# A change to a kernel

A Trainium2 kernel in raw Bass. Each change is traced through the code before it is run; then its result is given, and at the end why.

## The inputs

From the reference program:

~~~python
kernel_name = 'mk_xattn_ffn_d2_seqx_r4_91e8bc'
~~~

The reference program's inputs, by name, type and shape:

~~~text
x: float32 [4, 512, 512]
ctx_1024: float32 [4, 512, 256]
L0_xattn_in_proj_w: float32 [512, 256]
L0_xattn_conv_w: float32 [512, 1, 4]
L0_xattn_conv_b: float32 [512]
L0_xattn_x_proj_w: float32 [48, 512]
L0_xattn_dt_proj_w: float32 [512, 16]
L0_xattn_dt_proj_b: float32 [512]
L0_xattn_A_log: float32 [512, 16]
L0_xattn_D: float32 [512]
L0_ffn_Wr: float32 [512, 32]
L0_ffn_Wg: float32 [32, 512, 352]
L0_ffn_Wu: float32 [32, 512, 352]
L0_ffn_Wd: float32 [32, 352, 512]
L0_ffn_Wsg: float32 [512, 1408]
L0_ffn_Wsu: float32 [512, 1408]
L0_ffn_Wsd: float32 [1408, 512]
L0_ffn_Wse: float32 [512, 1]
L1_xattn_Wq: float32 [512, 512]
L1_xattn_bq: float32 [512]
L1_xattn_Wk: float32 [256, 512]
L1_xattn_bk: float32 [512]
L1_xattn_Wv: float32 [256, 512]
L1_xattn_bv: float32 [512]
L1_xattn_Wkv_dca: float32 [256, 1024]
L1_xattn_bkv_dca: float32 [1024]
L1_xattn_qn_w: float32 [32]
L1_xattn_qn_b: float32 [32]
L1_xattn_kn_w: float32 [32]
L1_xattn_kn_b: float32 [32]
L1_xattn_kn_dca_w: float32 [32]
L1_xattn_kn_dca_b: float32 [32]
L1_xattn_Wo: float32 [512, 512]
L1_xattn_bo: float32 [512]
L1_ffn_router_w: float32 [512, 32]
L1_ffn_router_bias: float32 [32]
L1_ffn_w_gate: float32 [32, 512, 256]
L1_ffn_w_up: float32 [32, 512, 256]
L1_ffn_w_down: float32 [32, 256, 512]
L1_ffn_sw_gate: float32 [512, 512]
L1_ffn_sw_up: float32 [512, 512]
L1_ffn_sw_down: float32 [512, 512]
~~~

## The kernel

This version passes the check below. Parts that the changes do not touch are left out, as marked.

~~~python
from contextlib import ExitStack
import numpy as np
import concourse.bass as bass
from concourse import mybir
F32 = mybir.dt.float32
BF16 = mybir.dt.bfloat16
I32 = mybir.dt.int32
ALU = mybir.AluOpType
ACT = mybir.ActivationFunctionType
AX_X = mybir.AxisListType.X
P = 128
B, S, H = 4, 512, 512
T = B * S
NT = T // P
TB = S // P
KH = H // P
# ... lines 17 to 19 left out
NST, RK, CONV = 16, 16, 4
XD = RK + 2 * NST
E = 32
F0, FS0, CAP, K0 = 352, 1408, 64, 4
# ... lines 24 to 32 left out
XW = H + 32
# ... lines 34 to 71 left out
    c["ident"] = pl.sb("ident", [P, P])
# ... lines 73 to 106 left out
def mamba_stage(nc, pl0, c, I, D, x):
    with ExitStack() as ctx:
# ... lines 109 to 132 left out
        gate = pl.sb("gate", [P, TB, S])
# ... lines 134 to 139 left out
        ve = pl.sb("ve", [P, NT])
        rs = pl.sb("rs", [P, NT])
# ... lines 142 to 145 left out
        sem = {n: pl.sem0("m_" + n) for n in (
            "win", "weights", "xin", "ctxin", "pad", "aexp", "aneg", "diag", "inproj", "xpadc", "conv", "u", "xproj",
            "xdc", "bcout", "bcin0", "bcin1", "bcin2", "bcin3", "dtmm", "abs", "relu", "exp", "onep", "corr", "ln",
            "soft", "dt", "du", "dA", "dBu", "scan", "hc", "dterm", "sum", "stats", "ve", "rs", "nb", "gate", "yz",
            "tr", "xadd", "zfill", "tap", "tapped")}
        bcin = [sem[f"bcin{q}"] for q in range(RING)]
        n_zero = NSLOT0 // P
        flat = "p t s -> p (t s)"
# ... lines 154 to 157 left out
        with nc.Block() as block:
            @block.sync
            def _(sp):
# ... lines 161 to 175 left out
                sp.dma_start(w_in[:, :, :], I["in_projT"].rearrange("(k p) n -> p k n", p=P)).then_inc(sem["win"], 16)
# ... lines 177 to 198 left out
            def _(pool):
                def fill(i):
                    wide = bc(c["zeros"][:, :], 1, H // P)
                    if i <= (T + P) // P:
                        r = T + i * P
                        pool.dma_start(D["x0"][r:r + P, :].rearrange("p (c z) -> p c z", z=P), wide).then_inc(sem["zfill"], 16)
                    else:
                        r = (i - (T + P) // P - 1) * P
                        pool.dma_start(D["xs0"][r:r + P, 0:H].rearrange("p (c z) -> p c z", z=P), wide).then_inc(sem["zfill"], 16)
                        pool.dma_start(D["xs0"][r:r + P, H:], c["zeros"][:, 0:XW - H]).then_inc(sem["zfill"], 16)
                pool.wait_ge(sem["ve"], 1)
                pool.tensor_tensor(rs[:, :], ve[:, :], c["minus_half"][:, 0:NT], ALU.pow).then_inc(sem["rs"], 1)
# ... lines 211 to 225 left out
            def _(act):
# ... lines 227 to 247 left out
                def gates(b):
                    act.wait_ge(sem["nb"], 1)
                    act.wait_ge(sem["rs"], 1)
                    if b > 0:
                        act.wait_ge(sem["tr"], TB * b)
                    for t in range(TB):
                        j = b * TB + t
                        act.activation(gate[:, t, :], x[:, j, :], ACT.Silu, scale=rs[:, j:j + 1],
                                       bias=nb[:, j:j + 1]).then_inc(sem["gate"], 1)
                def rows(b):
                    act.wait_ge(sem["xproj"], b + 1)
                    if b > 0:
                        act.wait_ge(sem["bcout"], 16 * b)
                    act.activation(xd[:, :], ps_w[0:XD, 0, :], ACT.Copy).then_inc(sem["xdc"], 1)
# ... lines 262 to 280 left out
                act.wait_ge(sem["pad"], 1)
# ... lines 282 to 321 left out
            def _(dve):
                dve.memset(xpad[:, :, 0:CONV - 1], 0.0).then_inc(sem["pad"], 1)
# ... lines 324 to 327 left out
                        dve.tensor_scalar(c_diag[:, t, j, :], c["ident"][:, :], conv_w[:, t, j:j + 1], None, ALU.mult)\
                           .then_inc(sem["diag"], 1)
                for t in range(TB):
                    dve.tensor_scalar(d_diag[:, t, :], c["ident"][:, :], d_col[:, t:t + 1], None, ALU.mult)\
# ... lines 332 to 343 left out
                def statistics():
                    dve.wait_ge(sem["xin"], 16)
                    for j in range(NT):
                        dve.bn_stats(st[:, j, :], x[:, j, :]).then_inc(sem["stats"], 1)
                    dve.wait_ge(sem["stats"], NT)
                    for j in range(NT):
                        dve.bn_aggr(mv[:, j, :], st[:, j, :]).then_inc(sem["stats"], 1)
                    dve.wait_ge(sem["stats"], 2 * NT)
                    dve.tensor_scalar(ve[:, :], mv[:, :, 1], LN_EPS, None, ALU.add).then_inc(sem["ve"], 1)
                def offsets():
                    dve.wait_ge(sem["rs"], 1)
# ... lines 355 to 381 left out
                def gated(b):
                    for t in range(TB):
                        dve.wait_ge(sem["gate"], TB * b + t + 1)
                        dve.wait_ge(sem["sum"], 2 * (NST * (b + 1) - 1) + t // HB + 1)
                        dve.tensor_tensor(gate[:, t, :], ps_y[:, t, :], gate[:, t, :], ALU.mult).then_inc(sem["yz"], 1)
                def added(b, ts):
                    for t in ts:
                        dve.wait_ge(sem["tr"], TB * b + t + 1)
# ... lines 390 to 439 left out
            def _(pe):
# ... lines 441 to 465 left out
                def rows(b):
                    pe.wait_ge(sem["u"], TB * (b + 1))
                    for k in range(KH):
                        i = pe.matmul(ps_w[0:XD, 0, :], w_xp[:, k, :], u[:, k, :], start=k == 0, stop=k == KH - 1)
                    i.then_inc(sem["xproj"], 1)
# ... lines 471 to 484 left out
                def turned(b, ls):
                    for lt in ls:
# ... lines 487 to 492 left out
                        i.then_inc(sem["tr"], 1)
# ... lines 494 to 500 left out
                pe.wait_ge(sem["win"], 16)
# ... lines 502 to 504 left out
                pe.wait_ge(sem["pad"], 1)
# ... lines 506 to 535 left out
def select(dve, pause, step, vals, m8, k, W, seg, gt, eq, cnt, cum):
    flat = "p t e -> p (t e)"
# ... lines 538 to 541 left out
    step(dve.tensor_tensor(gt, vals, kth, ALU.is_gt), wait=False)
    step(dve.tensor_tensor(eq, vals, kth, ALU.is_equal))
    step(dve.tensor_reduce(cnt, gt, AX_X, ALU.add), wait=False)
# ... lines 545 to 549 left out
def route_stage(nc, c, I, D, x, L, route, ahead=None, out=None):
    K, FS = (K0, FS0) if L == 0 else (K1, FS1)
    FC = FS // P
    NR = E + 1 if L == 0 else E
# ... lines 554 to 558 left out
    with ExitStack() as ctx:
# ... lines 560 to 563 left out
        wg = sb("wg", [P, KH, FS])
        wu = sb("wu", [P, KH, FS])
        wd = sb("wd", [P, FC, H])
        if L == 0:
            xn, xnT = route["xn"], route["xnT"]
        else:
            xn = sb("xn", [P, NT, XW])
            xnT = sb("xnT", [P, B, KH, S])
# ... lines 572 to 575 left out
        ve = sb("ve", [P, 2, TB])
        rs = sb("rs", [P, 2, TB])
# ... lines 578 to 599 left out
        gate = sb("gate", [P, NT])
# ... lines 601 to 604 left out
        if L == 1:
# ... lines 606 to 620 left out
        ps_t = pl.ps(R + "ps_t", [P, 2, S])
        ps_r = pl.ps(R + "ps_r", [P, 512])
        ps_p = pl.ps(R + "ps_p", [P, 512])
        ps_g = pl.ps(R + "ps_g", [P, 2, S])
        ps_u = pl.ps(R + "ps_u", [P, 2, S])
        ps_l = (ps_r, ps_p)
        lgT = [v[:, :, :].rearrange("p t e -> p (t e)") for v in (pos, sel)]
        sem = {n: pl.sem(R + n) for n in (
            "win", "wrin", "stats", "ve", "rs", "xn", "tr", "xnT", "logits", "lgT", "back", "lg", "centred", "score", "gate",
# ... lines 630 to 637 stand in the diff
            @block.sync
            def _(sp):
# ... lines 640 to 647 stand in the diff
                    def load(dst, src):
                        sp.dma_start(dst, src).then_inc(sem["ahead"], 16)
                        loads[0] += 1
                    for b in range(B):
                        sp.wait_ge(sem["xadd"], 1 + TB * (b + 1))
                        sp.dma_start(D["x0"][b * S:(b + 1) * S, :].rearrange("(t p) h -> p t h", p=P),
                                     x[:, b * TB:(b + 1) * TB, :]).then_inc(sem["xout"], 16)
                        if b == 0:
                            sp.wait_ge(sem["scat"], 16 * NT * K)
                            tile_weights(I, W, 0, load)
                            sp.wait_ge(sem["u"], 1 + FC)
                            load(A["wk"], I["wkv"][:, 0:H].rearrange(tiled, p=P))
                            load(A["bk"], I["bkv"][:, 0:H].to_broadcast([P, H]))
                            load(A["bq"], I["bq"].to_broadcast([P, H]))
                            sp.wait_ge(sem["xout"], 1 + 16)
                            load(A["wkd"], I["wkvd"][:, 0:H].rearrange(tiled, p=P))
                            load(A["wvd"], I["wkvd"][:, H:].rearrange(tiled, p=P))
                        if b == 1:
                            sp.wait_ge(sem["u"], 1 + 2 * FC)
                            load(A["wq"], I["wq"].rearrange(tiled, p=P))
                            sp.wait_ge(sem["xout"], 1 + 32)
                            load(A["bkd"], I["bkvd"][:, 0:H].to_broadcast([P, H]))
                            for k in range(KC):
# ... lines 671 to 676 stand in the diff
                    sp.wait_ge(sem["ahead"], 1 + 16 * loads[0])
                else:
                    sp.dma_start(out[T:T + P, :].rearrange("p (a z) -> p a z", z=P), bc(c["zeros"][:, :], 1, H // P))\
                      .then_inc(sem["xout"], 16)
                    sp.wait_ge(sem["eid"], 1 + 1)
                    sp.dma_start(D["expert"].rearrange("(p a) o -> p (a o)", a=2), tei[:, :]).then_inc(sem["eidout"], 16)
# ... lines 683 to 692 left out
            def _(pool):
                pool.memset(seg[:, :, :], 1.0).then_inc(sem["ones"], 1)
                pool.memset(seg_t[:, :, :], 1.0).then_inc(sem["ones"], 1)
                if L == 1:
                    pool.memset(seg8[:, :, :], 1.0).then_inc(sem["ones"], 1)
                pool.wait_ge(sem["ones"], 1 + 2 + L)
# ... lines 699 to 703 left out
                for b in range(B):
                    pool.wait_ge(sem["ve"], 1 + b + 1)
                    pool.tensor_tensor(rs[:, b % 2, :], ve[:, b % 2, :], c["minus_half"][:, 0:TB], ALU.pow).then_inc(sem["rs"], 1)
# ... lines 707 to 714 left out
            def _(act):
                def turned(b):
                    for t in range(b * TB, (b + 1) * TB):
                        act.wait_ge(sem["tr"], 1 + t + 1)
                        act.activation(xnT[:, b, :, (t % TB) * P:(t % TB + 1) * P],
                                       ps_t[:, t % 2, :].rearrange("p (k s) -> p k s", s=P), ACT.Copy).then_inc(sem["xnT"], 1)
                    act.wait_ge(sem["logits"], 1 + b + 1)
                    if b >= 2:
                        act.wait_ge(sem["back"], 1 + b - 1)
                    act.activation(lgT[b % 2][0:NR, :], ps_l[b % 2][0:NR, :], ACT.Copy).then_inc(sem["lgT"], 1)
                def scores(b):
                    act.wait_ge(sem["back"], 1 + b + 1)
                    back = ps_l[b % 2][:, 0:TB * NR].rearrange("p (t e) -> p t e", e=NR)
                    if L == 0:
                        act.activation(lgs[:, b * TB:(b + 1) * TB, :], back, ACT.Copy).then_inc(sem["lg"], 1)
                    else:
                        act.activation(sc[:, b * TB:(b + 1) * TB, :], back, ACT.Sigmoid).then_inc(sem["lg"], 1)
                def gated(b, f):
# ... lines 733 to 736 left out
                    else:
                        act.wait_ge(sem["h"], 1 + FC * b)
# ... lines 739 to 746 left out
                if L == 0:
                    act.wait_ge(sem["lg"], 1 + B)
                    act.activation(gate[:, :], lgs[:, :, E], ACT.Sigmoid).then_inc(sem["gate"], 1)
                    act.wait_ge(sem["centred"], 1 + 1)
                    act.activation(sc[:, :, :], sc[:, :, :], ACT.Exp).then_inc(sem["score"], 1)
# ... lines 752 to 755 left out
            def _(dve):
# ... lines 757 to 765 left out
                def statistics(b):
                    for j in range(TB):
                        if b > 0:
                            dve.wait_ge(sem["stats"], 1 + 2 * TB * b)
                        dve.bn_stats(st[:, j, :], x[:, b * TB + j, :]).then_inc(sem["stats"], 1)
                    dve.wait_ge(sem["stats"], 1 + 2 * TB * b + TB)
                    for j in range(TB):
                        if b >= 2:
                            dve.wait_ge(sem["xn"], 1 + TB * (b - 1))
                        dve.bn_aggr(mv[:, b % 2, j, :], st[:, j, :]).then_inc(sem["stats"], 1)
                    dve.wait_ge(sem["stats"], 1 + 2 * TB * (b + 1))
                    if b >= 2:
                        dve.wait_ge(sem["rs"], 1 + b - 1)
                    dve.tensor_scalar(ve[:, b % 2, :], mv[:, b % 2, :, 1], LN_EPS, None, ALU.add).then_inc(sem["ve"], 1)
                def normalised(b):
                    dve.wait_ge(sem["rs"], 1 + b + 1)
                    for j in range(TB):
                        t = b * TB + j
                        dve.tensor_scalar(xn[:, t, 0:H], x[:, t, :], mv[:, b % 2, j, 0:1], rs[:, b % 2, j:j + 1],
                                          ALU.subtract, ALU.mult).then_inc(sem["xn"], 1)
                def product(b, f):
                    n = FC * b + f
                    dve.wait_ge(sem["sg"], 1 + n + 1)
                    dve.wait_ge(sem["u"], 1 + n + 1)
                    if f == 0:
                        dve.wait_ge(sem["down"], 1 + TB * b)
                    dve.tensor_tensor(h[:, f, :], ps_u[:, f % 2, :], sg[:, f % 2, :], ALU.mult)\
                       .then_inc(sem["h"], 1)
                def slots_of(b, base1, between=None):
                    bt = slice(b * TB, (b + 1) * TB)
                    slot, weight, kept = few[:, 0, :, :], few[:, 1, :, :], hit[:, :, 0, :]
                    step(dve.tensor_tensor(slot, pos[:, bt, :], bc(base1[:, :], 1, TB), ALU.add))
                    if L == 0:
                        step(dve.scalar_tensor_tensor(out=kept, in0=pos[:, bt, :], scalar=float(CAP),
                                                      in1=sel[:, bt, :], op0=ALU.is_lt, op1=ALU.mult))
                        step(dve.tensor_tensor(weight, sc[:, bt, :], kept, ALU.mult), wait=False)
                        step(dve.tensor_tensor(slot, slot, kept, ALU.mult))
                    else:
                        step(dve.tensor_copy(weight, sc[:, bt, :]), wait=False)
                        step(dve.tensor_tensor(slot, slot, sel[:, bt, :], ALU.mult))
                    pause()
                    for j in range(TB):
                        step(dve.max(k8[:, j, :], slot[:, j, :]), wait=j == TB - 1)
                    if between:
                        between()
                    for j in range(TB):
                        step(dve.tensor_tensor(hit[:, j, :, :], bc(slot[:, j, :], 1, K), bc(k8[:, j, 0:K], 2, E),
                                               ALU.is_equal), wait=j == TB - 1)
                    for j in range(TB):
                        step(dve.tensor_tensor(hit[:, j, :, :], hit[:, j, :, :], bc(weight[:, j, :], 1, K), ALU.mult),
                             wait=j == TB - 1)
                    ks = k8[:, :, 0:K]
                    wsel = xn[:, bt, H:H + K]
                    step(dve.tensor_reduce(wsel, hit[:, :, :, :], AX_X, ALU.add), wait=False)
                    step(dve.tensor_scalar(tk[:, :, :], ks, 1.0, float(SKIP), ALU.is_lt, ALU.mult))
                    step(dve.tensor_tensor(tk[:, :, :], tk[:, :, :], ks, ALU.add))
                    step(dve.tensor_scalar(scat[:, bt, 0:K], tk[:, :, :], -1.0, None, ALU.add), wait=False)
                    dve.tensor_copy(xn[:, bt, H + K:H + 2 * K], ks).then_inc(sem["idx"], 1)
# ... lines 824 to 839 left out
                dve.wait_ge(sem["lg"], 1 + B)
                dve.wait_ge(sem["seg"], 1 + 2 + L)
                dve.wait_ge(sem["iota"], 1 + 1)
                step(dve.tensor_copy(xn[:, :, XU - 1], token_i[:, :]), wait=False)
                if L == 0:
                    step(dve.tensor_reduce(mx[:, :], lgs[:, :, 0:E], AX_X, ALU.max))
                    dve.tensor_tensor(sc[:, :, :], lgs[:, :, 0:E], bc(mx[:, :], 2, E), ALU.subtract)\
                       .then_inc(sem["centred"], 1)
                    dve.wait_ge(sem["score"], 1 + 1)
                    chosen_from = sc
                    product(0, FIRST)
                else:
                    dve.wait_ge(sem["wrin"], 1 + 32)
# ... lines 853 to 889 left out
                if L == 0:
                    base1 = c["slot0"]
                else:
# ... lines 893 to 905 left out
                    step(dve.tensor_scalar(te[:, :], te[:, :], float(E - 1), None, ALU.min))
                    dve.tensor_copy(tei[:, :], te[:, :]).then_inc(sem["eid"], 1)
                    base1 = base
                slots_of(0, base1, lambda: product(0, FIRST + 2))
                if L == 0:
# ... lines 911 to 923 stand in the diff
                        for f in range(FC):
                            product(b, f)
                        add_shared(b)
                else:
                    product(0, 3)
                    add_shared(0)
                    for b in range(1, B):
                        for f in range(2):
                            product(b, f)
                        slots_of(b, base1, lambda: product(b, 2))
                        product(b, 3)
                        add_shared(b)
            @block.tensor
            def _(pe):
                pe.wait_ge(sem["wrin"], 1 + 16 * n_r)
                def turn(b):
                    for t in range(b * TB, (b + 1) * TB):
                        pe.wait_ge(sem["xn"], 1 + t + 1)
                        if t >= 2:
                            pe.wait_ge(sem["xnT"], 1 + t - 1)
                        for k in range(KH):
                            i = pe.transpose(ps_t[:, t % 2, k * P:(k + 1) * P], xn[:, t, k * P:(k + 1) * P], c["ident"][:, :])
                        i.then_inc(sem["tr"], 1)
                def logits(b):
                    pe.wait_ge(sem["xnT"], 1 + TB * (b + 1))
                    if b >= 2:
                        pe.wait_ge(sem["lg"], 1 + b - 1)
                    for k in range(KH):
                        i = pe.matmul(ps_l[b % 2][0:NR, :], wr[:, k, :], xnT[:, b, k, :], start=k == 0, stop=k == KH - 1)
                    i.then_inc(sem["logits"], 1)
                def back(b):
                    pe.wait_ge(sem["lgT"], 1 + b + 1)
# ... lines 956 to 958 left out
                    i.then_inc(sem["back"], 1)
                def chunk(b, f):
                    n = FC * b + f
                    for src, ps, w, taken in (("g", ps_g, wg, "sg"), ("u", ps_u, wu, "h")):
                        pe.wait_ge(sem[taken], 1 + (n - 1 if f >= 2 else FC * b))
# ... lines 964 to 967 left out
                def positions():
                    pe.wait_ge(sem["sel"], 1 + 1)
                    pe.wait_ge(sem["lg"], 1 + B)
                    flat = "p t e -> p (t e)"
                    pe.matmul(ps_p[:, :], c["before_bf"][:, :], selb[:, :, :].rearrange(flat), start=True, stop=False)
                    i = pe.matmul(ps_p[:, :], c["ones_bf"][:, :], earlier[:, :, :].rearrange(flat), start=False, stop=True)
                    if L == 1:
                        i = pe.matmul(ps_r[:, 0:E], c["ones_bf"][:, :], allb[:, :], start=True, stop=True)
                    i.then_inc(sem["pos"], 1)
                def down(b):
                    pe.wait_ge(sem["h"], 1 + FC * (b + 1))
                    for j in range(TB):
                        pe.wait_ge(sem["xadd"], 1 + (TB * b + j - 1 if j >= 2 else TB * b))
                        for f in range(FC):
                            i = pe.matmul(ps_t[:, j % 2, :], h[:, f, j * P:(j + 1) * P], wd[:, f, :],
                                          start=f == 0, stop=f == FC - 1)
                        i.then_inc(sem["down"], 1)
                for b in range(B):
                    turn(b)
                    logits(b)
                    if b > 0:
# ... lines 989 to 1003 stand in the diff
                        chunk(b, f)
                    down(b)
def attention_tiles(pl, xnT, x):
    a = {"xnT": xnT}
    flat = lambda b: xnT[:, b, :, :].rearrange("p k n -> p (k n)")
    a["wk"] = flat(0)[:, 0:KC * H].rearrange("p (k n) -> p k n", k=KC)
    a["bk"] = flat(0)[:, KC * H:KC * H + H]
    a["bq"] = flat(0)[:, KC * H + H:KC * H + 2 * H]
    a["wq"] = xnT[:, 1, :, :]
# ... lines 1013 to 1018 stand in the diff
    a["bkd"] = room[:, 4 * H:5 * H]
    a["ctxd1"] = room[:, 5 * H:5 * H + KC * B * DCA].rearrange("p (k b s) -> p k b s", k=KC, b=B)
    a["mean"] = room[:, 5 * H + 256:5 * H + 256 + KH * NH]
    a["ctxd"] = room[:, 6 * H:7 * H].rearrange("p (k b h s) -> p k b h s", k=KC, b=B, h=HG)
# ... lines 1023 to 1029 left out
def tile_views(tile):
    g = 2 * KH * F0
    return {"wg": tile[:, 0:g].rearrange("p (e k f) -> p e k f", e=2, k=KH),
            "wu": tile[:, g:2 * g].rearrange("p (e k f) -> p e k f", e=2, k=KH),
            "wd": tile[:, 2 * g:2 * g + 6 * H].rearrange("p (e c n) -> p e c n", e=2, c=3)}
def tile_weights(I, W, t, load):
    FR = F0 - 2 * P
    for w in ("wg", "wu"):
        load(W[w].rearrange("p e k f -> p e (k f)"), I[w + "0"][2 * t:2 * t + 2, :, :].rearrange("e (p k) f -> p e (k f)", k=KH))
    for z in range(2):
        load(W["wd"][:, z, 0:2, :], I["wd0"][2 * t + z, 0:2 * P, :].rearrange("(c p) n -> p c n", p=P))
        load(W["wd"][0:FR, z, 2, :], I["wd0"][2 * t + z, 2 * P:F0, :])
def expert_stage0(nc, c, I, D, x, A, first):
    FR = F0 - 2 * P
    TILES = E // 2
    RING = 3
    XR = RING + 1
# ... lines 1047 to 1051 left out
    number = {name: i for i, name in enumerate(n for t in sorted(items) for n in items[t])}
    heads = [("K", 0), ("K", 1), ("K", 2), ("K", 3), ("KD", 0)]
    head_no = {name: i for i, name in enumerate(heads)}
    with ExitStack() as ctx:
        pl = Pools(nc, ctx)
# ... lines 1057 to 1062 stand in the diff
        hT = pl.sb("e0_hT", [P, 2, 3, P])
        yo = pl.sb("e0_yo", [P, RING, H])
        slot_i = pl.sb("e0_sloti", [P, TILES], I32)
        slot1 = pl.sb("e0_slot1", [P, TILES])
        spare_i = pl.sb("e0_sparei", [P, 1], I32)
        spare1 = pl.sb("e0_spare1", [P, 1])
        which = pl.sb("e0_which", [P, 1])
        mine = pl.sb("e0_mine", [P, 2, K0])
        wrow = pl.sb("e0_wrow", [P, RING, 1])
        pad = pl.sb("e0_pad", [P, 2, 1])
# ... lines 1073 to 1079 left out
        wk, bk, wq, bq, kT, kd, dv, hw, hb, one, mix = (A[n] for n in ("wk", "bk", "wq", "bq", "kT0", "kd", "dv", "hw", "hb",
                                                                       "one", "mix"))
        wkd, wvd, bkd, ctxd1, mean, ctxd, kdt, hd, hsq, ctxT = (A[n] for n in ("wkd", "wvd", "bkd", "ctxd1", "mean", "ctxd",
                                                                               "kdt", "hd", "hsq", "ctxT"))
        ps_x = pl.ps("e0_psx", [P, 512])
# ... lines 1085 to 1089 left out
        sem = {n: pl.sem0("e0_" + n) for n in (
            "in0", "in1", "in2", "row0", "row1", "row2", "row3", "hin", "maskin", "tr", "xsT", "g", "u", "sg", "h", "htr", "hT",
            "down", "yo", "out", "preset", "iota", "named", "chosen", "rowed", "dest", "const", "ctxd", "meaned", "centred",
            "full0", "full1", "free0", "free1", "cent", "sq", "var", "rstd", "hn", "scaled", "mixed", "kdm")}
        landed_in = [sem[f"in{q}"] for q in range(RING)]
        row_in = [sem[f"row{q}"] for q in range(XR)]
# ... lines 1096 to 1100 left out
        def landed(eng, name):
            eng.wait_ge(full[number[name] % 2], number[name] // 2 + 1)
        def emptied(ins, name):
            ins.then_inc(free[number[name] % 2], 1)
        def taken(eng, name):
            eng.wait_ge(free[number[name] % 2], number[name] // 2 + 1)
        with nc.Block() as block:
            @block.sync
            def _(sp):
                def rows(t):
                    sp.dma_start(xs[:, t % XR, :], D["xs0"][t * P:(t + 1) * P, :]).then_inc(row_in[t % XR], 16)
                def fetch(t):
                    q = t % RING
                    if t >= RING:
                        sp.wait_ge(sem["down"], t - RING + 1)
                        sp.wait_ge(sem["dest"], t - RING + 1)
# ... lines 1117 to 1123 stand in the diff
                for i in range(HG):
                    sp.dma_start(hw[i * HD:(i + 1) * HD, :], I["headnorm"]).then_inc(sem["hin"], 16)
                sp.wait_ge(sem["const"], 9)
                sp.dma_start(mask_r[ND:, :, :], mask_r[0:ND, :, :]).then_inc(sem["maskin"], 16)
                for t in range(RING, TILES):
                    fetch(t)
            @block.gpsimd
            def _(pool):
                pool.iota(slot_i[:, :], [[P, TILES]], base=1, channel_multiplier=1).then_inc(sem["iota"], 1)
                pool.iota(spare_i[:, :], [[1, 1]], base=T + 1, channel_multiplier=1).then_inc(sem["iota"], 1)
                pool.memset(which[:, :], float(T + P)).then_inc(sem["const"], 1)
# ... lines 1135 to 1139 left out
                pool.affine_select(out=which[:, :], in_=which[:, :], compare_op=ALU.is_ge, fill=0.0, base=-CAP,
# ... lines 1141 to 1176 left out
            def _(act):
                def gate(t):
# ... lines 1179 to 1221 left out
            def _(dve):
                def turned_rows(t):
                    dve.wait_ge(sem["tr"], t + 1)
                    if t >= 2:
                        dve.wait_ge(sem["u"], t - 1)
                    dve.tensor_copy(xsT[:, t % 2, :, :], ps_x[:, :].rearrange("p (k s) -> p k s", s=P)).then_inc(sem["xsT"], 1)
                def turned_hidden(t):
                    dve.wait_ge(sem["htr"], t + 1)
                    dve.tensor_copy(hT[:, t % 2, 0:2, :], ps_h[:, 0:2 * P].rearrange("p (c s) -> p c s", s=P))
                    dve.tensor_copy(hT[0:FR, t % 2, 2, :], ps_h[0:FR, 2 * P:3 * P]).then_inc(sem["hT"], 1)
                def product(t):
                    dve.wait_ge(sem["sg"], t + 1)
                    dve.wait_ge(sem["u"], t + 1)
# ... lines 1235 to 1253 stand in the diff
                def centre(w, count):
                    m = mean[:, 0:count]
                    if centred[0]:
                        dve.wait_ge(sem["centred"], centred[0])
# ... lines 1258 to 1263 left out
                    dve.tensor_tensor(w, w, bc(m, 2, HD), ALU.subtract).then_inc(sem["centred"], 1)
                    centred[0] += 1
# ... lines 1266 to 1290 left out
                def mixing():
# ... lines 1292 to 1294 left out
                    dve.tensor_scalar(mix[:, :], c["ident"][:, :], hw[:, 2:3], None, ALU.mult).then_inc(sem["mixed"], 1)
# ... lines 1296 to 1311 left out
                dve.tensor_copy(slot1[:, :], slot_i[:, :]).then_inc(sem["preset"], 1)
# ... lines 1313 to 1316 left out
                for t in range(TILES):
# ... lines 1318 to 1341 left out
                    if t == 8:
                        centre(by_khead(wq), KH * NH)
                    if t == 9:
                        centre(by_head(bq), NH)
                    if t == 10:
                        mixing()
            @block.tensor
            def _(pe):
# ... lines 1350 to 1360 stand in the diff
                    n = t // RING + (1 if t % RING > 0 else 0)
                    if n > 0:
                        pe.wait_ge(landed_in[t % RING], 16 * LOADS * n)
                    for ps, w, name in ((ps_g, "wg", "g"), (ps_u, "wu", "u")):
                        if t > 0:
                            pe.wait_ge(sem["sg"] if name == "g" else sem["h"], t)
                        for k in range(KH):
                            for z in range(2):
                                i = pe.matmul(ps[half(z), 0:F0], xsT[:, t % 2, k, half(z)], W[t % RING][w][:, z, k, :],
                                              start=k == 0, stop=k == KH - 1, tile_position=(0, z * CAP),
                                              skip_group_check=True)
                        i.then_inc(sem[name], 1)
                def turn_hidden(t):
# ... lines 1374 to 1376 left out
                    for f, m in chunks:
                        i = pe.transpose(ps_h[0:m, f * P:(f + 1) * P], h[:, t % 2, f * P:f * P + m], ident[:, :])
# ... lines 1379 to 1402 left out
                def key(j):
                    pe.wait_ge(sem["centred"], 2)
# ... lines 1405 to 1415 left out
                def dca_key():
                    pe.wait_ge(sem["centred"], 4)
# ... lines 1418 to 1439 left out
def expert_weights(sp, I, W, e, s, sem):
    for a, name in ((0, "wg1"), (1, "wu1")):
        sp.dma_start(W["wgu"][:, s, :, a * F1:(a + 1) * F1], I[name][bass.ds(e, 1), :, :]
                     .rearrange("o (p k) f -> p (o k) f", k=KH)).then_inc(sem, 16)
    sp.dma_start(W["wd"][:, s, :, :], I["wd1"][bass.ds(e, 1), :, :]
                 .rearrange("o (p c) n -> p (o c) n", c=F1 // P)).then_inc(sem, 16)
def expert_stage1(nc, c, I, D, x, ends, W, out):
    with ExitStack() as ctx:
# ... lines 1448 to 1453 left out
        wgu, wd = W["wgu"], W["wd"]
        xs = pl.sb("e1_xs", [P, RING, XW])
# ... lines 1456 to 1462 left out
        slot1 = pl.sb("e1_slot1", [P, NTILE1])
        spare_i = pl.sb("e1_sparei", [P, 1], I32)
        spare1 = pl.sb("e1_spare1", [P, 1])
        mine = pl.sb("e1_mine", [P, 2, K1])
        wrow = pl.sb("e1_wrow", [P, RING, 1])
        pad = pl.sb("e1_pad", [P, 2, 1])
        dest = pl.sb("e1_dest", [P, RING, 1], I32)
        ps_x = pl.ps("e1_psx", [P, 2, 512])
# ... lines 1471 to 1473 left out
        sem = {n: pl.sem("e1_" + n) for n in ("ids", "w0", "w1", "w2", "w3", "ready", "tr", "xsT", "gu", "sg", "h",
# ... lines 1475 to 1480 left out
        with nc.Block() as block:
            @block.sync
            def _(sp):
                sp.dma_start(ids[0:1, :], D["expert"][0:NTILE1, :].rearrange("n o -> o n")).then_inc(sem["ids"], 16)
# ... lines 1485 to 1501 left out
            def _(pool):
                pool.iota(slot_i[:, :], [[P, NTILE1]], base=1, channel_multiplier=1).then_inc(sem["iota"], 1)
                pool.iota(spare_i[:, :], [[1, 1]], base=T + 1, channel_multiplier=1).then_inc(sem["iota"], 1)
                def load(t, q):
                    pool.dma_start(xs[:, q, :], D["xs1"][bass.ds(t * P, P), :]).then_inc(rows_in[q], 16)
# ... lines 1507 to 1514 left out
                def reload(t, q):
                    hold(pool, sem["tr"], 1 + t + 1, c["held"])
# ... lines 1517 to 1533 left out
            def _(act):
                def gate(t, q):
# ... lines 1536 to 1560 left out
            def _(dve):
                def turned_rows(t, q):
                    dve.wait_ge(sem["tr"], 1 + t + 1)
# ... lines 1564 to 1570 left out
                def product(t, q):
                    dve.wait_ge(sem["sg"], 1 + t + 1)
                    dve.tensor_tensor(h[:, q % 2, :], ps_g[:, q % 2, F1:], sg[:, q % 2, :], ALU.mult).then_inc(sem["h"], 1)
                def addressed(t, q):
                    row = xs[:, q, :]
# ... lines 1576 to 1578 left out
                    dve.scalar_tensor_tensor(out=mine[:, q % 2, :], in0=row[:, H + K1:H + 2 * K1], scalar=slot1[:, bass.ds(t, 1)],
                                             in1=row[:, H:H + K1], op0=ALU.is_equal, op1=ALU.mult).then_inc(sem["named"], 1)
                    dve.scalar_tensor_tensor(out=pad[:, q % 2, :], in0=row[:, H + 2 * K1:H + 2 * K1 + 1], scalar=0.0, in1=spare1[:, :],
                                             op0=ALU.is_equal, op1=ALU.mult).then_inc(sem["named"], 1)
                    dve.wait_ge(sem["named"], 1 + 2 * (t + 1))
                    dve.tensor_reduce(wrow[:, q, :], mine[:, q % 2, :], AX_X, ALU.add).then_inc(sem["chosen"], 1)
# ... lines 1585 to 1596 left out
                dve.tensor_copy(slot1[:, :], slot_i[:, :]).then_inc(sem["preset"], 1)
                dve.tensor_copy(spare1[:, :], spare_i[:, :]).then_inc(sem["preset"], 1)
                dve.wait_ge(sem["preset"], 1 + 2)
                dve.wait_ge(sem["tr"], 1 + 1)
                dve.tensor_copy(xsT[:, 0, :, :], ps_x[:, 0, :].rearrange("p (k s) -> p k s", s=P)).then_inc(sem["xsT"], 1)
# ... lines 1602 to 1607 left out
            def _(pe):
                def turn_rows(q, landed_count):
# ... lines 1610 to 1612 left out
                    j.then_inc(sem["tr"], 1)
# ... lines 1614 to 1654 left out
def attention_stage(nc, c, I, D, x, A):
# ... lines 1656 to 1696 left out
    with ExitStack() as ctx:
# ... lines 1698 to 1709 left out
        xn = sb("xn", [P, 2, H])
        xnT = sb("xnT", [P, 2, KH, P])
        st = sb("st", [P, TB, 6])
        mv = sb("mv", [P, 2, TB, 2])
        ve = sb("ve", [P, TB])
        rs = sb("rs", [P, 2, TB])
# ... lines 1716 to 1732 left out
        sem = {n: pl.sem0("a_" + n) for n in (
            "win", "ctx0", "ctx1", "xhalf", "summed", "meaned",
            "stats", "ve", "rs", "xn", "full0", "full1", "free0", "free1", "cent", "sq", "var", "root", "rstd", "hn",
            "sdmax", "sdsub", "sdexp", "sdsum", "sdinv",
            "pd", "zfill", "s1", "max", "s2", "exp", "add", "acc", "recip", "scaledo", "bias")}
# ... lines 1738 to 1744 left out
        def landed(eng, name):
            eng.wait_ge(full[number[name] % 2], number[name] // 2 + 1)
        def emptied(ins, name):
            ins.then_inc(free[number[name] % 2], 1)
        def taken(eng, name):
            eng.wait_ge(free[number[name] % 2], number[name] // 2 + 1)
        def pair_bank(which, i, z):
            return 2 * (pair_no[which, i, z] % 3)
        with nc.Block() as block:
            @block.sync
            def _(sp):
# ... lines 1756 to 1758 left out
                def row_in(b):
                    sp.dma_start(x[:, b * TB:(b + 1) * TB, :], D["x0"][b * S:(b + 1) * S, :].rearrange("(t p) h -> p t h", p=P))\
                      .then_inc(xin[b], 16)
                tiled = "(k p) n -> p k n"
                row_in(0)
                sp.dma_start(acc[:, :, :], D["x0"][T + P:T + P + S, :].rearrange("(t p) h -> p t h", p=P)).then_inc(sem["xhalf"], 16)
# ... lines 1765 to 1768 left out
                sp.dma_start(wv[:, :, :], I["wkv"][:, H:].rearrange(tiled, p=P)).then_inc(sem["win"], 16)
                sp.dma_start(bv2[:, :, :], I["bvcols"].rearrange("p (a g) -> p a g", a=2)).then_inc(sem["win"], 16)
                sp.dma_start(wo[:, :, :], I["wo"].rearrange(tiled, p=P)).then_inc(sem["win"], 16)
                sp.dma_start(bo[:, :], I["bo"].to_broadcast([P, H])).then_inc(sem["win"], 16)
                assert NSLOT1 % (B * P) == 0
                for b in range(B):
# ... lines 1775 to 1777 left out
                    with sp.Fori(0, NSLOT1 // (B * P)) as i:
# ... lines 1779 to 1781 left out
                        sp.dma_start(slots[:, H:], c["zeros"][:, 0:XW - H]).then_inc(sem["zfill"], 16)
                sp.wait_ge(sem["zfill"], 32 * (NSLOT1 // P))
            @block.gpsimd
            def _(pool):
                def token_scale(b):
                    pool.wait_ge(sem["ve"], b + 1)
                    pool.tensor_tensor(rs[:, b % 2, :], ve[:, :], c["minus_half"][:, 0:TB], ALU.pow).then_inc(sem["rs"], 1)
# ... lines 1789 to 1797 left out
                def biased(b):
                    pool.wait_ge(sem["win"], 16 * 4)
                    pool.wait_ge(sem["xn"], TB * (b + 1))
# ... lines 1801 to 1807 left out
                        .then_inc(sem["add"], 1)
                def add_second(G):
                    pool.wait_ge(sem["exp"], 2 * (TB * G + 3))
                    pool.wait_ge(sem["add"], G + 1)
# ... lines 1812 to 1814 left out
                for b in range(1, B):
                    pool.wait_ge(xin[b], 16)
                    rows = D["x0"][T + P + b * S:T + P + (b + 1) * S, :].rearrange("(t p) h -> p t h", p=P)
# ... lines 1818 to 2007 left out
                            dve.wait_ge(sem["ve"], b)
                        dve.bn_stats(st[:, j, :], x[:, b * TB + j, :]).then_inc(sem["stats"], 1)
                    dve.wait_ge(sem["stats"], 2 * TB * b + TB)
                    for j in range(TB):
                        dve.bn_aggr(mv[:, b % 2, j, :], st[:, j, :]).then_inc(sem["stats"], 1)
                    dve.wait_ge(sem["stats"], 2 * TB * (b + 1))
                    if b > 0:
                        dve.wait_ge(sem["rs"], b)
                    dve.tensor_scalar(ve[:, :], mv[:, b % 2, :, 1], LN_EPS, None, ALU.add).then_inc(sem["ve"], 1)
                def token_norm(b, j):
                    dve.wait_ge(sem["rs"], b + 1)
# ... lines 2019 to 2022 left out
                                      ALU.subtract, ALU.mult).then_inc(sem["xn"], 1)
# ... lines 2024 to 2125 left out
                dve.wait_ge(sem["win"], 16 * 4)
# ... lines 2127 to 2230 left out
            def _(pe):
                ident = c["ident"]
# ... lines 2233 to 2252 left out
                    pe.wait_ge(sem["win"], 16 * 4)
# ... lines 2254 to 2257 left out
                    pe.wait_ge(sem["xn"], TB * b + j + 1)
# ... lines 2259 to 2489 left out
def program(nc, I, out, upto=9):
    with ExitStack() as ctx:
        pl = Pools(nc, ctx)
        D = {"bc": nc.dram_tensor("bc_rows", (B * 2 * NST, S), F32).ap(),
             "xs0": nc.dram_tensor("slots_in0", (NSLOT0, XW), F32).ap(),
             "xs1": nc.dram_tensor("slots_in1", (NSLOT1, XW), F32).ap(),
             "x0": nc.dram_tensor("x_after0", (2 * (T + P), H), F32).ap(),
             "expert": nc.dram_tensor("tile_expert", (2 * P, 1), I32).ap()}
# ... lines 2498 to 2502 left out
        with ExitStack() as held:
            shared = Pools(nc, held)
            xnT0 = shared.sb("r0_xnT", [P, B, KH, S])
            A = attention_tiles(shared, xnT0, x)
# ... lines 2507 to 2510 left out
                          "xn": tile0[:, :].rearrange("p (t w) -> p t w", t=NT)}
# ... lines 2512 to 2517 left out
        if upto >= 5:
            route1 = {"scat": pl.sb("scat1", [P, NT, K1], I32), "ends": pl.sb("ends", [1, 1 + E], I32)}
            W = {"wgu": pl.sb("e1_wgu", [P, RING1, KH, 2 * F1]), "wd": pl.sb("e1_wd", [P, RING1, F1 // P, H])}
# ... lines 2521 to 2560 left out
    I = {k: nc.dram_tensor("in_" + k, v.shape, mybir.dt.from_np(v.dtype), kind="ExternalInput").ap()
         for k, v in host.items()}
# ... lines 2563 to 2566 left out
~~~

## The check

Each version is built for the chip and then run in the instruction-level simulator with its race detector on. The run must end, and the outputs must be finite and agree with the reference within bounds. A version can fail by a data race, a semaphore race, a deadlock, NaN or inf, wrong values, a read of memory that it has not written, or a refusal by the build. The simulator fills memory that was never written with NaN and refuses most reads of bytes that still belong to an earlier tile.

## Change 1, to the kernel above

~~~diff
--- before.py
+++ after.py
@@ -630,8 +630,8 @@
             "chain", "sel", "pos", "idx", "g", "u", "sg", "h", "down", "xadd", "eid", "eidout", "iota", "ones", "seg", "xout", "ahead")}
         sem["scat"] = pl.sem0(R + "scat")
         tiled = "(k p) n -> p k n"
-        n_in = 3
         FIRST = 3 if L == 0 else 0
+        parts = ((0, FIRST * P), (FIRST * P, FS)) if L == 0 else ((0, FS),)
         n_r = 2 if L == 1 else 1
         pl.start_at_one()
         with nc.Block() as block:
@@ -640,8 +640,9 @@
                 sp.dma_start(wr[:, :, :], I[f"wr{L}"].rearrange(tiled, p=P)).then_inc(sem["wrin"], 16)
                 if L == 1:
                     sp.dma_start(bias[:, :], I["rbias"].to_broadcast([P, E])).then_inc(sem["wrin"], 16)
-                sp.dma_start(wg[:, :, :], I[f"wsg{L}"].rearrange(tiled, p=P)).then_inc(sem["win"], 16)
-                sp.dma_start(wu[:, :, :], I[f"wsu{L}"].rearrange(tiled, p=P)).then_inc(sem["win"], 16)
+                for f0, f1 in parts:
+                    for w, name in ((wg, "wsg"), (wu, "wsu")):
+                        sp.dma_start(w[:, :, f0:f1], I[f"{name}{L}"][:, f0:f1].rearrange(tiled, p=P)).then_inc(sem["win"], 16)
                 sp.dma_start(wd[:, :, :], I[f"wsd{L}"].rearrange(tiled, p=P)).then_inc(sem["win"], 16)
                 if L == 0:
                     A, W, loads = route["A"], route["W"], [0]
@@ -671,6 +672,8 @@
                                 load(A["ctxd1"][:, k, :, :], I["ctxT"][k * P:(k + 1) * P, :]
                                      .rearrange("p (b s) -> p b s", b=B)[:, :, S2:])
                         if b == 2:
+                            sp.wait_ge(sem["u"], 1 + B * FC)
+                            load(A["row0"], D["xs0"][0:P, :])
                             sp.wait_ge(sem["xout"], 1 + 48)
                             load(A["ctxT"], I["ctxT"][:, 0:S].rearrange(tiled, p=P))
                     sp.wait_ge(sem["xout"], 1 + 16 * B)
@@ -911,13 +914,16 @@
                     dve.wait_ge(sem["gate"], 1 + 1)
                     product(0, 6)
                     slots_of(1, base1, lambda: product(0, 7))
-                    product(0, 8)
-                    slots_of(2, base1, lambda: product(0, 9))
-                    product(0, 10)
+                    for f in (8, 9, 10):
+                        product(0, f)
                     add_shared(0)
                     product(1, 0)
-                    slots_of(3, base1, lambda: product(1, 1))
-                    for f in range(2, FC):
+                    product(1, 1)
+                    slots_of(2, base1, lambda: product(1, 2))
+                    product(1, 3)
+                    product(1, 4)
+                    slots_of(3, base1, lambda: product(1, 5))
+                    for f in range(6, FC):
                         product(1, f)
                     add_shared(1)
                     for b in range(2, B):
@@ -989,15 +995,15 @@
                         back(b - 1)
                     if b < FIRST:
                         if b == 0:
-                            pe.wait_ge(sem["win"], 1 + 16 * n_in)
+                            pe.wait_ge(sem["win"], 1 + 16 * 2)
                         chunk(0, b)
                 back(B - 1)
-                if FIRST == 0:
-                    pe.wait_ge(sem["win"], 1 + 16 * n_in)
+                pe.wait_ge(sem["win"], 1 + 16 * 2 * len(parts))
                 for f in range(FIRST, FC):
                     chunk(0, f)
                     if f == FIRST + 2:
                         positions()
+                pe.wait_ge(sem["win"], 1 + 16 * (2 * len(parts) + 1))
                 down(0)
                 for b in range(1, B):
                     for f in range(FC):
@@ -1013,6 +1019,7 @@
     a["kd"] = flat(2)[:, 0:B * NG * ND].rearrange("p (b g n) -> p b g n", b=B, g=NG)
     a["dv"] = flat(2)[:, B * NG * ND:2 * B * NG * ND].rearrange("p (a g n) -> p a g n", a=2, g=NG)
     a["kT0"] = xnT[:, 3, :, :]
+    a["row0"] = flat(3)[:, 0:XW]
     room = x[:, :, :].rearrange("p a b -> p (a b)")
     a["wkd"] = room[:, 0:KC * H].rearrange("p (k n) -> p k n", k=KC)
     a["wvd"] = room[:, 2 * H:4 * H].rearrange("p (k n) -> p k n", k=KC)
@@ -1057,6 +1064,8 @@
         ctx.callback(pl.clear)
         W = [first] + [tile_views(pl.sb(f"e0_w{q}", [P, NT * XW])) for q in range(1, RING)]
         xs = pl.sb("e0_xs", [P, XR, XW])
+        row = lambda t: A["row0"] if t == 0 else xs[:, t % XR, :]
+        row_there = lambda eng, t: eng.wait_ge(row_in[t % XR], 16 * (t // XR + (1 if t % XR > 0 else 0)))
         xsT = pl.sb("e0_xsT", [P, 2, KH, P])
         sg = pl.sb("e0_sg", [P, F0])
         h = pl.sb("e0_h", [P, 2, F0])
@@ -1117,7 +1126,6 @@
                     if t + 1 < TILES:
                         rows(t + 1)
                     tile_weights(I, W[q], t, lambda dst, src: sp.dma_start(dst, src).then_inc(landed_in[q], 16))
-                rows(0)
                 rows(1)
                 for t in range(1, RING):
                     fetch(t)
@@ -1235,19 +1243,20 @@
                     dve.tensor_tensor(h[:, t % 2, :], ps_u[:, 0:F0], sg[:, :], ALU.mult).then_inc(sem["h"], 1)
                 def addressed(t):
                     q = t % RING
-                    row = xs[:, t % XR, :]
-                    dve.wait_ge(row_in[t % XR], 16 * (t // XR + 1))
+                    r = row(t)
+                    if t > 0:
+                        row_there(dve, t)
                     if t >= RING:
                         dve.wait_ge(sem["yo"], t - RING + 1)
                         dve.wait_ge(sem["out"], 16 * (t - RING + 1))
-                    dve.scalar_tensor_tensor(out=mine[:, t % 2, :], in0=row[:, H + K0:H + 2 * K0], scalar=slot1[:, t:t + 1],
-                                             in1=row[:, H:H + K0], op0=ALU.is_equal, op1=ALU.mult).then_inc(sem["named"], 1)
-                    dve.scalar_tensor_tensor(out=pad[:, t % 2, :], in0=row[:, H + 2 * K0:H + 2 * K0 + 1], scalar=0.0,
+                    dve.scalar_tensor_tensor(out=mine[:, t % 2, :], in0=r[:, H + K0:H + 2 * K0], scalar=slot1[:, t:t + 1],
+                                             in1=r[:, H:H + K0], op0=ALU.is_equal, op1=ALU.mult).then_inc(sem["named"], 1)
+                    dve.scalar_tensor_tensor(out=pad[:, t % 2, :], in0=r[:, H + 2 * K0:H + 2 * K0 + 1], scalar=0.0,
                                              in1=spare1[:, :], op0=ALU.is_equal, op1=ALU.mult).then_inc(sem["named"], 1)
                     dve.wait_ge(sem["named"], 2 * (t + 1))
                     dve.tensor_reduce(wrow[:, q, :], mine[:, t % 2, :], AX_X, ALU.add).then_inc(sem["chosen"], 1)
                     dve.scalar_tensor_tensor(out=row_f[:, t % 2, :], in0=pad[:, t % 2, :], scalar=-1.0,
-                                             in1=row[:, H + 2 * K0:H + 2 * K0 + 1], op0=ALU.add, op1=ALU.add).then_inc(sem["rowed"], 1)
+                                             in1=r[:, H + 2 * K0:H + 2 * K0 + 1], op0=ALU.add, op1=ALU.add).then_inc(sem["rowed"], 1)
                     dve.wait_ge(sem["rowed"], t + 1)
                     dve.tensor_tensor(dest[:, q, :], row_f[:, t % 2, :], which[:, :], ALU.add).then_inc(sem["dest"], 1)
                 meant, centred = [0], [0]
@@ -1350,11 +1359,11 @@
                 half = lambda z: slice(z * CAP, (z + 1) * CAP)
                 ident = c["ident"]
                 def turn_rows(t):
-                    pe.wait_ge(row_in[t % XR], 16 * (t // XR + 1))
                     if t > 0:
+                        row_there(pe, t)
                         pe.wait_ge(sem["xsT"], t)
                     for k in range(KH):
-                        i = pe.transpose(ps_x[:, k * P:(k + 1) * P], xs[:, t % XR, k:H:KH], ident[:, :])
+                        i = pe.transpose(ps_x[:, k * P:(k + 1) * P], row(t)[:, k:H:KH], ident[:, :])
                     i.then_inc(sem["tr"], 1)
                 def up(t):
                     pe.wait_ge(sem["xsT"], t + 1)
~~~

### Trace

1. The hunks, in order.
   - Route, names: `n_in` goes. `parts` is ((0,384),(384,1408)) for L=0 and ((0,FS),) for L=1.
   - Route, sync: `wg`/`wu` loads go per column part, all on `sem["win"]`; `wd` follows on the same semaphore.
   - Route, sync, `b == 2`: waits `u`, then loads `A["row0"]` from `D["xs0"][0:P, :]`.
   - Route, vector: `slots_of(2)` and `slots_of(3)` move later among the `product` calls.
   - Route, tensor: three waits on `win`, at 1+32, 1+32*len(parts), 1+16*(2*len(parts)+1).
   - `attention_tiles`: `row0` is `flat(3)[:, 0:XW]`, over `kT0`.
   - Expert 0: `row`, `row_there`; `rows(0)` removed; `addressed` and `turn_rows` use them.

2. Shapes first. FC = 1408/128 = 11. `chunk(0, 0..2)` is needed before `back(B - 1)`, and each chunk takes 128 columns of `wg` and `wu`, so chunks 0, 1, 2 use columns 0:384, exactly the first part. Chunks 3 to 10 use 384:1408. The slice `I[...][:, f0:f1].rearrange(tiled, p=P)` gives [128, KH, 384] and then [128, KH, 1024], matching `w[:, :, f0:f1]`. Every byte of both tiles is loaded once.

3. Vector order. Old products ran (0,0..10), (1,0), and so on. The new sequence is (0,6), (0,7) within `slots_of(1)`, (0,8), (0,9), (0,10), `add_shared(0)`, (1,0), (1,1), (1,2) within `slots_of(2)`, (1,3), (1,4), (1,5) within `slots_of(3)`, then `range(6, FC)`. That is n = 6, 7, ..., 10, 11, 12, ..., 21, with none missing or repeated, so the `h` counts keep their meaning. `idx` still rises in the order b = 0, 1, 2, 3.

4. Could the later `slots_of` deadlock with `sp.wait_ge(sem["scat"], 16 * NT * K)` under `b == 0`? That wait needs all slots, the last of which vector makes during b=1. Vector there needs `sg` and `u` for n up to 16, and `down` at 1+TB for `product(1, 0)`. Tensor's `down(0)` waits `h` at 1+11 and `xadd`. None of these printed waits is on `xout`, `ahead` or anything else sync produces in the loop. No cycle shows.

5. `row0` source: it is loaded at `b == 2`, after the same queue waited for the whole of `scat` at `b == 0`. A wait for the full total means every scatter has landed, so `D["xs0"]` rows 0..127 are final. Destination: `flat(3)` has KH*S = 2048 columns, XW = 544 fits. Its readers are the matmuls of `chunk(3, f)`. The wait `sem["u"]` at 1+44 needs chunk n = 43, the last; within a chunk the `g` group is issued before `u`, and the TensorE page says matmuls complete in program order, so both are done reading. `logits(3)` reads it earlier still. The wait can be met: `chunk(3, ...)` depends on `down(2)`, which does not wait for sync. `load` adds to `loads[0]`, and the closing `ahead` wait is on the full total.

6. `row0` readers in expert 0: `turn_rows(0)` and `addressed(0)` skip the row wait, and the stage before ended with the `ahead` wait on sync. `row_there` by hand: t=1 gives 16*(0+1)=16; t=3 gives 16; t=4 gives 16*(1+0)=16, the first load into slot 0 now that `rows(0)` is gone; t=5 gives 32; t=15 gives 16*(3+1)=64, four loads (3, 7, 11, 15); t=12 gives 48, loads 4, 8, 12. All agree. Does a later write of `kT0` overtake tile 0? `key(j)` waits `sem["centred"]` at 2, which vector raises in `centre`, issued after its early `addressed`; the exact place of the keys is left out.

7. Now the `win` waits. Sync issues, for L=0, with no wait in between: `wg[0:384]`, `wu[0:384]`, `wg[384:1408]`, `wu[384:1408]`, `wd`. Each does `.then_inc(sem["win"], 16)`. Start value 1, final 1+80. Before the change the only wait was at 1 + 16*3, the full total, which no subset of increments could satisfy.
   The first wait is now `pe.wait_ge(sem["win"], 1 + 16 * 2)` before `chunk(0, 0)`. Can it be met by something other than the two first loads? The DMA page of the Trainium skill says that completion is not FIFO per issuing engine, that each of up to 16 engines posts its own increment, and that two DMAs in flight sharing one semaphore let later increments fill the count of an earlier one. Five DMAs are in flight here: 14 engines done with all of `wg` part 0, `wu` part 0 and part of `wg` part 1 can bring the value to 33 while two engines still write `wu` part 0. So the wait at 33 can pass with the first part not landed.

8. Is any line between the loads to order them? The printed sync lines are the loop over `parts` and the `wd` load directly after; no `sp.wait_ge` stands between. The wait on `wrin` at tensor's start concerns other transfers. So nothing ties the value 33 to the first pair. The second wait, 1+64, has the same defect against `wd`; the third, 1+80, is total and sound. For L=1, with `parts` of length 1, three loads are in flight and the wait at 1+32 is again intermediate.

9. Does the surrounding code count partial totals on one semaphore in this way elsewhere? The `xout` waits at 1+16, 1+32 and 1+48 each stand before the next `xout` store is issued, so they are full totals of what is in flight. Row loads use separate `row0`..`row3`, weights `in0`..`in2`, and `LOADS * n` with a refill held back by `down`. The printed multi-load waits are totals; the changed one is different in kind.

10. Weighing. Ordering of slots, the `row0` early load and the index arithmetic close; the riskiest of these, writing over `flat(3)`, closes on the wait for `u` at 1+44. What stays open is the wait on `win` at 33 with five unordered DMAs incrementing that semaphore, met before the expert stage. The same fault seen as data would be matmuls reading `wg`/`wu` while a load writes them, but the increments meeting a wait ambiguously is the direct form. The forecast is a semaphore race on `win` in the first route stage.

Verdict before the run: it fails with a semaphore race (chance of passing: 10 in 100).

### Result

The version failed with a semaphore race.

~~~text
SemaphoreRace: PE (I-4527) waits for semaphore $104 r0_win >= 33, which can be met by SP (I-3611) (incremented it to 17), SP (I-3612) (incremented it to 33) and also by SP (I-3614) (incremented it to 65), SP (I-3615) (incremented it to 81): on hardware the wait may pass after either.
~~~

## Trying a fix

Step 7 found this fault: PE's `r0_win >= 33` counts I-3611 and I-3612, presumably first `wg` and `wu`; I-3614 and I-3615 can meet it too. Separate counters for each column part and `wd` also mend step 8's waits, including L=1's.

~~~diff
--- before.py
+++ after.py
@@ -628,9 +628,10 @@
         sem = {n: pl.sem(R + n) for n in (
             "win", "wrin", "stats", "ve", "rs", "xn", "tr", "xnT", "logits", "lgT", "back", "lg", "centred", "score", "gate",
-            "chain", "sel", "pos", "idx", "g", "u", "sg", "h", "down", "xadd", "eid", "eidout", "iota", "ones", "seg", "xout", "ahead")}
+            "chain", "sel", "pos", "idx", "g", "u", "sg", "h", "down", "xadd", "eid", "eidout", "iota", "ones", "seg", "xout", "ahead",
+            "win1", "wdin")}
         sem["scat"] = pl.sem0(R + "scat")
         tiled = "(k p) n -> p k n"
         FIRST = 3 if L == 0 else 0
-        parts = ((0, FIRST * P), (FIRST * P, FS)) if L == 0 else ((0, FS),)
+        parts = ((0, FIRST * P, "win"), (FIRST * P, FS, "win1")) if L == 0 else ((0, FS, "win"),)
         n_r = 2 if L == 1 else 1
         pl.start_at_one()
@@ -641,8 +642,8 @@
                 if L == 1:
                     sp.dma_start(bias[:, :], I["rbias"].to_broadcast([P, E])).then_inc(sem["wrin"], 16)
-                for f0, f1 in parts:
+                for f0, f1, part_in in parts:
                     for w, name in ((wg, "wsg"), (wu, "wsu")):
-                        sp.dma_start(w[:, :, f0:f1], I[f"{name}{L}"][:, f0:f1].rearrange(tiled, p=P)).then_inc(sem["win"], 16)
-                sp.dma_start(wd[:, :, :], I[f"wsd{L}"].rearrange(tiled, p=P)).then_inc(sem["win"], 16)
+                        sp.dma_start(w[:, :, f0:f1], I[f"{name}{L}"][:, f0:f1].rearrange(tiled, p=P)).then_inc(sem[part_in], 16)
+                sp.dma_start(wd[:, :, :], I[f"wsd{L}"].rearrange(tiled, p=P)).then_inc(sem["wdin"], 16)
                 if L == 0:
                     A, W, loads = route["A"], route["W"], [0]
@@ -999,10 +1000,10 @@
                         chunk(0, b)
                 back(B - 1)
-                pe.wait_ge(sem["win"], 1 + 16 * 2 * len(parts))
+                pe.wait_ge(sem[parts[-1][2]], 1 + 16 * 2)
                 for f in range(FIRST, FC):
                     chunk(0, f)
                     if f == FIRST + 2:
                         positions()
-                pe.wait_ge(sem["win"], 1 + 16 * (2 * len(parts) + 1))
+                pe.wait_ge(sem["wdin"], 1 + 16)
                 down(0)
                 for b in range(1, B):
~~~

Each wait now asks for the full total of its semaphore: 33 for each pair of column loads and 17 for `wd`. In L=1 the only pair stays on `win`. The new names come from `pl.sem`, like their neighbours, so they should start at one. The risks are two more semaphores per route stage and a fault hidden behind the first, such as `row0` against left-out readers or key writes. Both weigh little. Chance of passing: 83 in 100.

The patched version passed the check.

The run confirms that separate counters remove the reported race, in the simulator only, as the patched version was not run on a chip. It does not test the counters for `win1`, `wdin` and layer 1 one by one. The forecast's start at one rests on the left-out body of `pl.sem`. The patch cures the fault and keeps the split loads, their early start and the `row0` load, for two more semaphores per route stage.

## Why change 1 failed

The deciding rule is on the Trainium skill's DMA page: completion is not FIFO per issuing engine, and of two DMAs in flight on one semaphore the later one's increments can fill the earlier one's count. Before the change, the wait at 49 was the full total of three loads, and that protected these lines.

A chip would be harmed: `chunk(0, 0)` could multiply by weights that have not yet landed (not run).

The trace in hindsight. The forecast was right, and steps 7 and 8 decided it. The example in step 7 recounts: 14 engines give 28 increments, two with only the first load done give 2, and 2 from the third load make 32, which takes the semaphore from 1 to 33. Of the increments after 33 the message itself names only those to 65 and 81, by issue order those of the second `wu` load and of `wd`, and not that of the third load.

The second fault that step 8 named, the wait at 65 open to `wd`, is gone in the patched version. Layer 1 still waits for 33, now the full total of two loads, because `wd` counts on `wdin`.

Steps 2 and 5 rested on the left-out body of `chunk`, and step 6 on the left-out place of the keys. The patched version keeps the `row0` load and the moved `slots_of` calls and passes, which settles those doubts for the check only.

To carry over. When one batch of DMA loads is split so that a consumer can start early, check that each wait is the full total of the DMAs on its semaphore, or that every DMA it does not count is ordered after the wait or after the counted loads have landed. Without that order, a prefix count on a shared semaphore does not identify which loads have landed.
